# A change to a kernel

A Trainium2 kernel in raw Bass. Each change is traced through the code before it is run; then its result is given, and at the end why.

## The inputs

From the reference program:

~~~python
kernel_name = 'mk_lm_tower_d1_tok_ids2048_r4_2ecb7e'
~~~

The reference program's inputs, by name, type and shape:

~~~text
x: int32 [16, 128]
L0_tok_W: float32 [32000, 512]
L0_tok_delta_values: float32 [32768]
L0_tok_token_indices: int32 [64]
L0_attn_w_q: float32 [512, 512]
L0_attn_w_k: float32 [128, 512]
L0_attn_w_v: float32 [128, 512]
L0_attn_w_o: float32 [512, 512]
L0_ffn_gate_weight: float32 [64, 512]
L0_ffn_w_gate: float32 [64, 512, 192]
L0_ffn_w_up: float32 [64, 512, 192]
L0_ffn_w_down: float32 [64, 192, 512]
~~~

## The kernel

This version passes the check below. Parts that the changes do not touch are left out, as marked.

~~~python
from contextlib import ExitStack
import concourse.bass as bass
from concourse import mybir
P = 128
F32 = mybir.dt.float32
BF16 = mybir.dt.bfloat16
I32 = mybir.dt.int32
U32 = mybir.dt.uint32
ALU = mybir.AluOpType
ACT = mybir.ActivationFunctionType
X = mybir.AxisListType.X
EPS = 1e-5
MASK = float(2.0 ** 100)
FAR = float(2 ** 22)
SLOTS = 4
class Chain:
    def __init__(self, eng, sem):
        self.eng, self.sem, self.count = eng, sem, 0
    def mark(self, ins):
        ins.then_inc(self.sem, 1)
        self.count += 1
    def wait(self):
        self.eng.wait_ge(self.sem, self.count)
    def restart(self):
        self.wait()
        self.eng.sem_clear(self.sem)
        self.count = 0
def hold(eng, sem, value, held):
    eng.wait_ge(sem, value)
    eng.sem_inc(held, 1)
def dedup_moe_lm_tower(nc, x, tok_w, tok_delta, tok_idx, w_q, w_k, w_v, w_o, gate_w, w_gate, w_up, w_down, out):
    B, S = x.shape
    VOCAB, D = tok_w.shape
    NTRAIN = tok_idx.shape[0]
    KVD = w_k.shape[0]
    E, _, I = w_gate.shape
    TOPK = 8
    DH = 16
    H = D // DH
    G = KVD // DH
    R = H // G
    C = D // P
    IC, IP = 2, I // 2
    ROWS = B * S
    NCH = ROWS // P + 1
    HALVES = G // 4
    PAIRS = (ROWS * TOPK // P + E) // 2
    TILES = 2 * PAIRS + 8
    assert S == P and C == 4 and R == 4 and G == 8 and H * DH == D
    xn_dram = nc.dram_tensor("xn_rows", (ROWS + P, D), F32).ap()
    y_dram = nc.dram_tensor("y_rows", (ROWS + P, D), F32).ap()
    list_dram = nc.dram_tensor("expert_lists", (NCH * P * E, 2), I32).ap()
    list_rows = list_dram.rearrange("(c r e) t -> r c (e t)", r=P, e=E)
    with ExitStack() as ctx:
        def sb(name, shape, dt=F32):
            return ctx.enter_context(nc.sbuf_tensor(name, shape, dt))
        def sem(name):
            return ctx.enter_context(nc.semaphore(name))
        bank = [ctx.enter_context(nc.psum_tensor(f"bank{i}", [P, 512], F32)) for i in range(8)]
        ident = sb("ident", [P, P])
        earlier = sb("earlier", [P, P])
        earlier_b = sb("earlier_b", [P, P], BF16)
        upto = sb("upto", [P, P], BF16)
        later = sb("later", [P, P])
        ones = sb("ones", [P, P])
        ones_b = sb("ones_b", [P, P], BF16)
        col = sb("col", [P, 256])
        row = sb("row", [P, 1])
        tile_starts = sb("tile_starts", [P, 16])
        zeros = sb("zeros", [P, D])
        pad_list = sb("pad_list", [P, E, 2], I32)
        wq_nat = sb("wq_nat", [P, C, D])
        wo_nat = sb("wo_nat", [P, C, D])
        wkv_nat = sb("wkv_nat", [P, 2, D])
        gw_nat = sb("gw_nat", [E, D])
        delta_nat = sb("delta_nat", [P, C, NTRAIN])
        wqT = sb("wqT", [P, C, D])
        woT = sb("woT", [P, C, D])
        wkvT = sb("wkvT", [P, C, 2 * KVD])
        gwT = sb("gwT", [P, C, E])
        delta = sb("delta", [NTRAIN, D])
        ids_row_i = sb("ids_row_i", [P, ROWS], I32)
        ids_col_i = sb("ids_col_i", [P, B], I32)
        train_i = sb("train_i", [P, NTRAIN], I32)
        ids_col = sb("ids_col", [P, B])
        train = sb("train", [P, NTRAIN])
        scratch = sb("scratch", [P, ROWS])
        same = sb("same", [P, ROWS])
        times = sb("times", [P, B])
        seen = sb("seen", [P, B])
        first = sb("first", [P, B])
        rank_in_seq = sb("rank_in_seq", [P, B])
        distinct = sb("distinct", [P, B])
        keep = sb("keep", [P, B])
        fill = sb("fill", [P, B + 1])
        skips = sb("skips", [P, B])
        offset = sb("offset", [P, B])
        slot_of = sb("slot_of", [P, B])
        first_slot = sb("first_slot", [P, B])
        chosen = sb("chosen", [P, B])
        rep_slot = sb("rep_slot", [P, B], I32)
        attrs = sb("attrs", [P, B, 4], BF16)
        low = sb("low", [P, B], I32)
        high = sb("high", [P, B], I32)
        ntiles_i = sb("ntiles_i", [1, 1], I32)
        pick = sb("pick", [P, B, P], BF16)
        rec = sb("rec", [P, 4])
        id_f = sb("id_f", [P, 1])
        id_i = sb("id_i", [P, 1], I32)
        seq_is = sb("seq_is", [P, B])
        valid_next = sb("valid_next", [P, 1])
        valid_now = sb("valid_now", [P, 1])
# ... lines 113 to 130 left out
        qT = sb("qT", [P, HALVES, R, P])
        kT = ids_row_i[:, 0:HALVES * 4 * P].bitcast(F32).rearrange("p (f i t) -> p f i t", f=HALVES, i=4)
        negmax = sb("negmax", [P, G, 4])
        probs = sb("probs", [P, 2, 4, P])
# ... lines 135 to 156 left out
        dest_f = sb("dest_f", [P, TOPK])
        dest = sb("dest", [P, TOPK], I32)
        list_rec = sb("list_rec", [P, TOPK, 2], I32)
        my_slot = sb("my_slot", [P, 1])
        lists = sb("lists", [P, NCH * E, 2], I32)
        count_e = sb("count_e", [E, 1])
        more = sb("more", [E, 16])
# ... lines 164 to 170 left out
        t_col = sb("t_col", [1, TILES])
        t_slot = sb("t_slot", [1, TILES], I32)
        total_i = sb("total_i", [1, 1], I32)
        tab_col = sb("tab_col", [1, TILES], I32)
        tab_exp = sb("tab_exp", [1, TILES], I32)
        tab_slot = sb("tab_slot", [1, TILES], I32)
        tab_upto = sb("tab_upto", [1, E], I32)
        tab_pairs = sb("tab_pairs", [1, 1], I32)
        wgu = sb("wgu", [P, SLOTS, 2, C * I])
        wdn = sb("wdn", [IP, SLOTS, IC * D])
        gidx = [sb(f"gidx{u}", [P, 1], I32) for u in range(2)]
        sidx = [sb(f"sidx{u}", [P, 1], I32) for u in range(2)]
        xg = [wo_nat[:, u, :].rearrange("p (a c) -> p a c", c=C) for u in range(2)]
        xgT = [wo_nat[:, 2 + u, :].rearrange("p (c t) -> p c t", c=C) for u in range(2)]
        y = [wkv_nat[:, u, :] for u in range(2)]
        final = [wq_nat[:, u, :] for u in range(4)]
        silu = sb("silu", [P, I])
        hid = [sb(f"hid{u}", [P, IP, IC]) for u in range(2)]
        hidT = [sb(f"hidT{u}", [IP, IC, P]) for u in range(2)]
        consts = sem("consts")
        ids_in = sem("ids_in")
        weights_in = sem("weights_in")
        pads_written = sem("pads_written")
        prep_psum = sem("prep_psum")
        prep_out = sem("prep_out")
        first_ready = sem("first_ready")
        ranks_psum = sem("ranks_psum")
        chosen_ready = sem("chosen_ready")
        reps_psum = sem("reps_psum")
        ntiles_ready = sem("ntiles_ready")
        reps_ready = sem("reps_ready")
        held = sem("held")
        dve_steps = sem("dve_steps")
        act_steps = sem("act_steps")
        pool_steps = sem("pool_steps")
        pick_ready = sem("pick_ready")
        rec_psum = sem("rec_psum")
        id_ready = sem("id_ready")
        row_gathered = sem("row_gathered")
        trained_ready = sem("trained_ready")
        trainedT_psum = sem("trainedT_psum")
# ... lines 212 to 278 left out
        BY_DVE = (0, 4)
        BY_ACT = tuple(g for g in range(G) if g not in BY_DVE)
        PREP = 12
        block = ctx.enter_context(nc.Block())
        @block.sync
        def _(sp):
            sp.sem_inc(rows_stored, 16)
            sp.sem_inc(h2_stored, 16)
            sp.dma_start(ids_col_i[:, :], x.rearrange("b s -> s b"), allow_slow_non_contiguous=True).then_inc(ids_in, 16)
            sp.dma_start(ids_row_i[:, :], x.rearrange("(o b) s -> o (b s)", o=1).broadcast_to([P, ROWS])).then_inc(ids_in, 16)
            sp.dma_start(train_i[:, :], tok_idx.rearrange("(o n) -> o n", o=1).broadcast_to([P, NTRAIN])).then_inc(ids_in, 16)
            sp.dma_start(delta_nat[:, :, :], tok_delta.rearrange("(c p n) -> p c n", c=C, p=P)).then_inc(weights_in, 16)
            sp.dma_start(wq_nat[:, :, :], w_q.rearrange("(c p) d -> p c d", p=P)).then_inc(weights_in, 16)
            sp.dma_start(wkv_nat[:, 0, :], w_k).then_inc(weights_in, 16)
            sp.dma_start(wkv_nat[:, 1, :], w_v).then_inc(weights_in, 16)
            sp.dma_start(wo_nat[:, :, :], w_o.rearrange("(c p) d -> p c d", p=P)).then_inc(weights_in, 16)
            sp.dma_start(gw_nat[:, :], gate_w).then_inc(weights_in, 16)
            sp.wait_ge(consts, 1)
            sp.dma_start(list_rows, pad_list[:, :, :].rearrange("p e t -> p (e t)").unsqueeze(1)
                         .broadcast_to([P, NCH, 2 * E])).then_inc(pads_written, 16)
            for rows in (xn_dram, y_dram):
                sp.dma_start(rows.rearrange("(c p) d -> p c d", p=P), zeros[:, :].unsqueeze(1).broadcast_to([P, NCH, D])
                             ).then_inc(pads_written, 16)
            def load_expert(e, s):
                sp.dma_start(wgu[:, s, 0, :], gate_v[e]).then_inc(slot_in[s], 16)
                sp.dma_start(wgu[:, s, 1, :], up_v[e]).then_inc(slot_in[s], 16)
                sp.dma_start(wdn[:, s, :], down_v[e]).then_inc(slot_in[s], 16)
            for s in range(SLOTS):
                load_expert(s, s)
            sp.wait_ge(ntiles_ready, 1)
            ntiles = sp.value_load(ntiles_i[0:1, 0:1], min_val=1, max_val=B)
            sp.wait_ge(pads_written, 48)
            with sp.Fori(0, ntiles) as n:
                sp.wait_ge(h2_ready, n + 1)
                sp.dma_start(y_dram[bass.ts(n, P), :], h2[:, :]).then_inc(h2_stored, 16)
                sp.wait_ge(xn2_ready, n + 1)
                sp.dma_start(xn_dram[bass.ts(n, P), :], xn[:, :]).then_inc(rows_stored, 16)
            def landed(turn, s):
                sp.wait_ge(slot_in[s], turn * 48)
                sp.sem_inc(expert_in, 1)
            sp.wait_ge(table_ready, 1)
            for s in range(2):
                landed(1, s)
            with sp.Fori(0, E // SLOTS - 1) as r:
                for s in range(SLOTS):
                    landed(r + 1 + (s + 2) // SLOTS, (s + 2) % SLOTS)
                    done = sp.value_load(tab_upto[0:1, bass.ds(r * SLOTS + s, 1)], min_val=1, max_val=TILES)
                    sp.wait_ge(y_psum, done)
                    load_expert((r + 1) * SLOTS + s, s)
            for s in range(2, SLOTS):
                landed(E // SLOTS, s)
            for b in range(B):
                sp.wait_ge(final_in[b % 4], 16 * (b // 4 + 1))
                sp.dma_start(out_v[b], final[b % 4]).then_inc(final_out[b % 4], 16)
            for u in range(4):
                sp.wait_ge(final_out[u], 16 * (B // 4))
        @block.gpsimd
        def _(pool):
# ... lines 337 to 339 left out
            iota = nc.gpsimd.iota
            kw = dict(allow_small_or_imprecise_dtypes=True)
            steps.mark(nc.gpsimd.memset(ones[:, :], 1.0))
            steps.mark(nc.gpsimd.memset(ones_b[:, :], 1.0))
            steps.mark(nc.gpsimd.memset(zeros[:, :], 0.0))
            steps.mark(nc.gpsimd.memset(pad_list[:, :, :], 0))
# ... lines 346 to 372 left out
            def gather_rows(t):
                hold(pool, id_ready, t + 1, held)
                nc.gpsimd.indirect_dma_start(w_row[:, :], None, tok_w, bass.IndirectOffsetOnAxis(ap=id_i[:, 0:1], axis=0),
                                             bounds_check=VOCAB - 1, oob_is_err=False).then_inc(row_gathered, 16)
            def inverse_root(k):
                pool.wait_ge(var_ready, k)
                nc.gpsimd.tensor_tensor(rstd[:, :], var_eps[:, :], minus_half[:, :], ALU.pow).then_inc(rstd_ready, 1)
            def scatter_lists(ks):
                for k in ks:
                    nc.gpsimd.indirect_dma_start(list_flat, bass.IndirectOffsetOnAxis(ap=dest[:, k:k + 1], axis=0),
                                                 list_rec[:, k, :], None, bounds_check=NCH * P * E - 1,
                                                 oob_is_err=False).then_inc(lists_scattered, 16)
            def lists_done(k):
                pool.wait_ge(lists_scattered, k * (16 * TOPK) + 16 * TOPK)
                pool.sem_inc(lists_free, 1)
            gather_rows(0)
            inverse_root(1)
            pool.wait_ge(pads_written, 48)
            with pool.Fori(0, ntiles) as n:
                gather_rows(n + 1)
# ... lines 393 to 399 left out
            lists_done(ntiles)
            pool.dma_start(lists[:, :, :].rearrange("p (c e) t -> p c (e t)", c=NCH), list_rows).then_inc(in_turn, 16)
            pool.wait_ge(table_ready, 1)
            pairs = pool.value_load(tab_pairs[0:1, 0:1], min_val=1, max_val=PAIRS)
# ... lines 404 to 406 left out
            def column(g):
                return pool.value_load(tab_col[0:1, bass.ds(g, 1)], min_val=0, max_val=NCH * E - 1)
            def gather(g, u):
                c = column(g)
                steps.mark(nc.gpsimd.tensor_copy(gidx[u][:, :], lists[:, bass.ds(c, 1), 0]))
                steps.wait()
                nc.gpsimd.indirect_dma_start(xg[u].rearrange("p a c -> p (a c)"), None, xn_dram,
                                             bass.IndirectOffsetOnAxis(ap=gidx[u][:, 0:1], axis=0),
                                             bounds_check=ROWS + P - 1, oob_is_err=False).then_inc(xg_in[u], 16)
            def scatter(g, u):
                c = column(g)
                steps.mark(nc.gpsimd.tensor_copy(sidx[u][:, :], lists[:, bass.ds(c, 1), 0]))
                steps.wait()
                nc.gpsimd.indirect_dma_start(y_dram, bass.IndirectOffsetOnAxis(ap=sidx[u][:, 0:1], axis=0), y[u],
                                             None, bounds_check=ROWS + P - 1, oob_is_err=True,
                                             compute_op=ALU.add).then_inc(in_turn, 16)
# ... lines 423 to 440 left out
            for u in range(2):
                hold(pool, xg_in[u], pairs * 16 + 32 - 16 * u, held)
            pool.wait_ge(reps_ready, 1)
            for b in range(B):
                if b >= 4:
                    pool.wait_ge(final_out[b % 4], 16 * (b // 4))
                nc.gpsimd.indirect_dma_start(final[b % 4], None, y_dram,
                                             bass.IndirectOffsetOnAxis(ap=rep_slot[:, b:b + 1], axis=0),
                                             bounds_check=ROWS + P - 1, oob_is_err=False).then_inc(final_in[b % 4], 16)
        @block.scalar
        def _(act):
# ... lines 452 to 462 left out
            def embed_delta(t):
                act.wait_ge(trainedT_psum, t + 1)
                nc.scalar.copy(trainedT[:, :], bank[3][0:NTRAIN, 128:256]).then_inc(trainedT_ready, 1)
            def embed_transposed(t):
                act.wait_ge(xn1T_psum, t + 1)
                nc.scalar.copy(xn1T.rearrange("p c t -> p (c t)"), bank[3][:, :]).then_inc(xn1T_ready, 1)
            def queries(t):
                act.wait_ge(q_psum, t + 1)
                for f in range(HALVES):
                    last = nc.scalar.mul(q_pad[:, f, :, :, 0:DH], bank[2][:, f * 256:f * 256 + 256]
                                         .rearrange("p (i r d) -> p r i d", r=R, d=DH), DH ** -0.5)
                last.then_inc(q_ready, 1)
            def keys_values(t):
                act.wait_ge(kv_psum, t + 1)
                nc.scalar.mul(v_aug[:, :, 0:DH], bank[0][:, KVD:2 * KVD].rearrange("p (g d) -> p g d", d=DH), rec[:, 2:3])
                nc.scalar.mul(v_aug[:, :, DH], ones[:, 0:G], rec[:, 2:3])
                for f in range(HALVES):
                    last = nc.scalar.copy(k_pad[:, f, :, 0:DH], bank[0][:, f * 64:f * 64 + 64]
                                          .rearrange("p (i d) -> p i d", d=DH))
                last.then_inc(kv_ready, 1)
            def transposed_queries(t):
                act.wait_ge(qkT_psum, t + 1)
                for f in range(HALVES):
                    nc.scalar.copy(qT[:, f, :, :].rearrange("p r t -> p (r t)"), bank[f][:, :]).then_inc(qT_ready, 1)
                nc.scalar.copy(h[:, :], h_next).then_inc(h_ready, 1)
            def transposed_probs(n, g):
                act.wait_ge(probsT_psum, n * G + g + 1)
                nc.scalar.copy(probsT[:, g % 2, :, :].rearrange("p r t -> p (r t)"), bank[4 + g % 2][:, :]
                               ).then_inc(probsT_act, 1)
# ... lines 492 to 523 left out
            def transposed_rows(g, u):
                act.wait_ge(xgT_psum, g + 1)
                nc.scalar.copy(xgT[u].rearrange("p c t -> p (c t)"), bank[u][:, :]).then_inc(xgT_ready, 1)
            def silu_gate(g, u, after=True):
                if after:
                    act.wait_ge(hid_ready, g)
                act.wait_ge(gu_psum, g + 1)
                nc.scalar.activation(silu[:, :], bank[2 + u][:, 0:I], ACT.Silu).then_inc(silu_ready, 1)
# ... lines 532 to 540 left out
        def _(dve):
            steps = Chain(dve, dve_steps)
            dve.sem_inc(y_ready, 2)
            step, wait = steps.mark, steps.wait
            ts, tt, stt, red = (nc.vector.tensor_scalar, nc.vector.tensor_tensor, nc.vector.scalar_tensor_tensor,
                                nc.vector.tensor_reduce)
            dve.wait_ge(ids_in, 48)
            for raw, ids in ((ids_row_i, scratch), (ids_col_i, ids_col), (train_i, train)):
                step(ts(ids[:, :], raw[:, :], 0.0, float(VOCAB), ALU.is_lt, ALU.mult))
                wait()
                step(tt(ids[:, :], ids[:, :], raw[:, :], ALU.add))
                wait()
                if ids is not train:
                    step(ts(ids[:, :], ids[:, :], float(VOCAB - 1), 0.0, ALU.min, ALU.max))
                    wait()
            dve.wait_ge(consts, 1)
            same_v = same[:, :].rearrange("p (b j) -> p b j", b=B)
            ids_v = scratch[:, :].rearrange("p (b j) -> p b j", b=B)
            step(tt(same_v, ids_v, ids_col[:, :].unsqueeze(2).broadcast_to([P, B, S]), ALU.is_equal))
            wait()
            step(red(times[:, :], same_v, X, ALU.add))
            step(tt(ids_v, same_v, later[:, :].unsqueeze(1).broadcast_to([P, B, S]), ALU.mult))
            wait()
            step(nc.vector.tensor_copy(attrs[:, :, 2], times[:, :]))
            step(red(seen[:, :], ids_v, X, ALU.add))
            wait()
            ts(first[:, :], seen[:, :], 0.0, None, ALU.is_equal).then_inc(first_ready, 1)
            step(nc.vector.tensor_copy(ids_col_i[:, :], ids_col[:, :]))
            wait()
            step(ts(low[:, :], ids_col_i[:, :], 255, None, ALU.bitwise_and))
            step(ts(high[:, :], ids_col_i[:, :], 8, None, ALU.logical_shift_right))
            wait()
            step(nc.vector.tensor_copy(attrs[:, :, 0], high[:, :]))
            step(nc.vector.tensor_copy(attrs[:, :, 1], low[:, :]))
            step(ts(attrs[:, :, 3], col[:, 0:B], 1.0, None, ALU.add))
            step(nc.vector.memset(kT, 0.0))
            dve.wait_ge(ranks_psum, 1)
            step(nc.vector.tensor_copy(rank_in_seq[:, :], bank[7][:, 0:B]))
            step(nc.vector.tensor_copy(distinct[:, :], bank[7][:, 64:64 + B]))
            step(nc.vector.memset(fill[:, 0:1], 0.0))
            wait()
            for b in range(B):
                step(ts(keep[:, b:b + 1], distinct[:, b:b + 1], fill[:, b:b + 1], float(P), ALU.add, ALU.is_le))
                wait()
                step(stt(out=fill[:, b + 1:b + 2], in0=fill[:, b:b + 1], scalar=keep[:, b:b + 1],
                         in1=distinct[:, b:b + 1], op0=ALU.mult, op1=ALU.add))
                wait()
            step(ts(keep[:, :], keep[:, :], -1.0, 1.0, ALU.mult, ALU.add))
            wait()
            step(nc.vector.tensor_tensor_scan(skips[:, :], keep[:, :], zeros[:, 0:B], 0.0, ALU.add, ALU.add))
            wait()
            ins = ts(ntiles_i[0:1, 0:1], skips[0:1, B - 1:B], 1.0, None, ALU.add)
            ins.then_inc(ntiles_ready, 1)
            step(stt(out=offset[:, :], in0=skips[:, :], scalar=float(P), in1=fill[:, 1:B + 1], op0=ALU.mult, op1=ALU.add))
            wait()
            step(tt(offset[:, :], offset[:, :], distinct[:, :], ALU.subtract))
            wait()
            step(tt(slot_of[:, :], offset[:, :], rank_in_seq[:, :], ALU.add))
            wait()
            tt(chosen[:, :], slot_of[:, :], first[:, :], ALU.mult).then_inc(chosen_ready, 1)
            step(stt(out=first_slot[:, :], in0=slot_of[:, :], scalar=1.0, in1=first[:, :], op0=ALU.add, op1=ALU.mult))
            wait()
            step(ts(first_slot[:, :], first_slot[:, :], -1.0, None, ALU.add))
            dve.wait_ge(ntiles_ready, 1)
            ntiles = dve.value_load(ntiles_i[0:1, 0:1], min_val=1, max_val=B)
            dve.wait_ge(prep_out, PREP)
            steps.restart()
            def pick_tokens(t):
                tt(pick[:, :, :], first_slot[:, :].unsqueeze(2).broadcast_to([P, B, P]),
                   col[:, 0:P].unsqueeze(1).broadcast_to([P, B, P]), ALU.is_equal).then_inc(pick_ready, 1)
                dve.wait_ge(pick_ready, t + 1)
                step(ts(first_slot[:, :], first_slot[:, :], -float(P), None, ALU.add))
            def embed_ids(t):
                dve.wait_ge(rec_psum, t + 1)
                step(nc.vector.tensor_copy(rec[:, :], bank[3][:, 0:4]))
                wait()
                step(stt(out=id_f[:, :], in0=rec[:, 0:1], scalar=256.0, in1=rec[:, 1:2], op0=ALU.mult, op1=ALU.add))
                wait()
                nc.vector.tensor_copy(id_i[:, :], id_f[:, :]).then_inc(id_ready, 1)
                ts(trained[:, 0:NTRAIN], train[:, :], id_f[:, 0:1], None, ALU.is_equal).then_inc(trained_ready, 1)
            def embed_sequences():
                step(ts(seq_is[:, :], col[:, 1:B + 1], rec[:, 3:4], None, ALU.is_equal))
                step(nc.vector.tensor_copy(valid_now[:, :], valid_next[:, :]))
                wait()
                step(ts(k_pad[:, :, :, DH:32].rearrange("p f i d -> p (f i) d"),
                        seq_is[:, :].unsqueeze(1).broadcast_to([P, G, B]), -1.0, None, ALU.add))
                step(ts(q_pad[:, :, :, :, DH:32].rearrange("p f r i d -> p (f r i) d"),
                        seq_is[:, :].unsqueeze(1).broadcast_to([P, H, B]), MASK, None, ALU.mult))
                step(ts(valid_next[:, :], rec[:, 2:3], 0.0, None, ALU.is_gt))
            def moments(src):
                step(nc.vector.bn_stats(stats[:, :], src))
                wait()
                step(nc.vector.bn_aggr(mv[:, :], stats[:, :]))
                wait()
                ts(var_eps[:, :], mv[:, 1:2], EPS, None, ALU.add).then_inc(var_ready, 1)
            def normalise(dst, src, k, ready):
                dve.wait_ge(rstd_ready, k)
                ts(dst, src, mv[:, 0:1], rstd[:, 0:1], ALU.subtract, ALU.mult).then_inc(ready, 1)
            def embed_rows(t):
                dve.wait_ge(row_gathered, t * 16 + 16)
                dve.wait_ge(delta_psum, t + 1)
                step(tt(h_next, w_row[:, :], bank[3][:, :], ALU.add))
                wait()
                moments(h_next)
            def transposed_keys(t):
                dve.wait_ge(qkT_psum, t + 1)
                for f in range(HALVES):
                    for i in range(4):
                        last = nc.vector.tensor_copy(kT[i * 32:i * 32 + 32, f, i, :],
                                                     bank[2][i * 32:i * 32 + 32, f * P:(f + 1) * P])
                    last.then_inc(kT_ready, 1)
            def route_top(k):
                dve.wait_ge(lexp_ready, k + 1)
                step(nc.vector.reciprocal(lrec[:, :], lsum[:, :]))
                wait()
                step(ts(score[:, :], lexp[:, :], lrec[:, 0:1], None, ALU.mult))
                wait()
                step(nc.vector.max(top[:, :], score[:, :]))
                wait()
                step(nc.vector.max_index(top_i[:, :], top[:, :], score[:, :]))
                step(red(topsum[:, :], top[:, :], X, ALU.add))
                wait()
                step(nc.vector.reciprocal(toprec[:, :], topsum[:, :]))
                step(nc.vector.tensor_copy(top_f[:, :], top_i[:, :]))
                wait()
            def route_mask(k):
                step(tt(is_e[:, :, :], col[:, 0:E].unsqueeze(1).broadcast_to([P, TOPK, E]),
                        top_f[:, :].unsqueeze(2).broadcast_to([P, TOPK, E]), ALU.is_equal))
                wait()
                step(red(mask[:, :], is_e[:, :, :].rearrange("p k e -> p e k"), X, ALU.add))
                wait()
                ts(mask_b[:, :], mask[:, :], valid[:, 0:1], None, ALU.mult).then_inc(mask_ready, 1)
            def route_ranks(k):
                dve.wait_ge(rank_psum, k + 1)
                step(tt(rank[:, :], taken[:, :], bank[7][:, 0:E], ALU.add))
                wait()
                step(tt(taken[:, :], taken[:, :], bank[7][:, E:2 * E], ALU.add))
            def route_lists(k):
                step(tt(picked[:, :, :], is_e[:, :, :], rank[:, :].unsqueeze(1).broadcast_to([P, TOPK, E]), ALU.mult))
                step(ts(far[:, :], valid[:, :], -FAR, FAR, ALU.mult, ALU.add))
                wait()
                step(red(rank_k[:, :], picked[:, :, :], X, ALU.add))
                wait()
                step(stt(out=dest_f[:, :], in0=rank_k[:, :], scalar=float(E), in1=top_f[:, :], op0=ALU.mult, op1=ALU.add))
                wait()
                dve.wait_ge(lists_free, k + 1)
                step(ts(dest[:, :], dest_f[:, :], far[:, 0:1], None, ALU.add))
                step(nc.vector.tensor_copy(list_rec[:, :, 0], my_slot[:, :].broadcast_to([P, TOPK])))
                step(ts(list_rec[:, :, 1].bitcast(F32), top[:, :], toprec[:, 0:1], None, ALU.mult))
                step(nc.vector.tensor_copy(valid[:, :], valid_now[:, :]))
                wait()
                ts(my_slot[:, :], my_slot[:, :], float(P), None, ALU.add).then_inc(list_ready, 1)
            pick_tokens(0)
            embed_ids(0)
            embed_sequences()
            pick_tokens(1)
            embed_rows(0)
            normalise(xn1, h_next, 1, xn1_ready)
            transposed_keys(0)
            dve.wait_ge(kv_ready, 1)
            embed_ids(1)
            steps.restart()
            with dve.Fori(0, ntiles) as n:
                def row_max(g):
                    dve.wait_ge(scores_psum, n * G + g + 1)
                    step(red(negmax[:, g, :], bank[g % 3][:, :].rearrange("p (i k) -> p i k", i=4), X, ALU.max))
                    wait()
                    ts(negmax[:, g, :], negmax[:, g, :], -1.0, None, ALU.mult).then_inc(max_ready, 1)
                for g in range(3):
                    row_max(g)
# ... lines 711 to 735 left out
                for f in range(HALVES):
                    o = bank[6 + f][:, 0:16 * 17].rearrange("p (h d) -> p h d", d=17)
                    last = tt(attn[:, f * 16:f * 16 + 16, :], o[:, :, 0:DH],
                              rden[:, f * 16:f * 16 + 16].unsqueeze(2).broadcast_to([P, 16, DH]), ALU.mult)
                last.then_inc(attn_ready, 1)
                pick_tokens(n + 2)
                dve.wait_ge(proj_psum, n + 1)
                dve.wait_ge(h2_stored, n * 16 + 16)
                tt(h2[:, :], h[:, :], bank[5][:, :], ALU.add).then_inc(h2_ready, 1)
                dve.wait_ge(h2_ready, n + 1)
                moments(h2[:, :])
# ... lines 747 to 753 left out
                wait()
                ts(lmax[:, :], lmax[:, :], -1.0, None, ALU.mult).then_inc(lmax_ready, 1)
                steps.restart()
            route_top(ntiles)
            route_mask(ntiles)
# ... lines 759 to 765 left out
            wait()
            step(red(tiles_e[:, :], more[:, :], X, ALU.add))
            wait()
            ts(tiles_eb[:, :], tiles_e[:, :], 1.0, None, ALU.max).then_inc(tiles_ready, 1)
# ... lines 770 to 778 left out
            wait()
            step(ts(t_end[:, :], t_exp[:, :], float(E), None, ALU.is_ge))
            step(tt(t_col[:, :], col[0:1, 0:TILES], t_used[:, :], ALU.subtract))
            step(ts(tab_pairs[:, :], total_i[:, :], 1, None, ALU.logical_shift_right))
            wait()
            step(stt(out=t_col[:, :], in0=t_col[:, :], scalar=float(E), in1=t_exp[:, :], op0=ALU.mult, op1=ALU.add))
            step(ts(t_exp[:, :], t_exp[:, :], float(E - 1), None, ALU.min))
            wait()
            step(ts(t_used[:, :], t_end[:, :], -1.0, 1.0, ALU.mult, ALU.add))
            step(nc.vector.tensor_copy(t_slot[:, :], t_exp[:, :]))
            step(ts(tab_exp[:, :], t_exp[:, :], 1.0, None, ALU.add))
            wait()
            step(tt(t_col[:, :], t_col[:, :], t_used[:, :], ALU.mult))
            step(ts(tab_slot[:, :], t_slot[:, :], SLOTS - 1, None, ALU.bitwise_and))
            wait()
            stt(out=tab_col[:, :], in0=t_end[:, :], scalar=float((NCH - 1) * E), in1=t_col[:, :], op0=ALU.mult,
                op1=ALU.add).then_inc(table_ready, 1)
            dve.wait_ge(reps_psum, 1)
            nc.vector.tensor_copy(rep_slot[:, :], bank[6][:, 0:B]).then_inc(reps_ready, 1)
            dve.wait_ge(table_ready, 1)
            dve.wait_ge(in_turn, 16)
            pairs = dve.value_load(tab_pairs[0:1, 0:1], min_val=1, max_val=PAIRS)
            def gate(g, u):
                c = dve.value_load(tab_col[0:1, bass.ds(g, 1)], min_val=0, max_val=NCH * E - 1)
                dve.wait_ge(silu_ready, g + 1)
                stt(out=hid[u][:, :, :].rearrange("p a c -> p (a c)"), in0=bank[2 + u][:, I:2 * I],
                    scalar=lists[:, bass.ds(c, 1), 1].bitcast(F32), in1=silu[:, :], op0=ALU.mult,
                    op1=ALU.mult).then_inc(hid_ready, 1)
            gate(0, 0)
            steps.restart()
            with dve.Fori(0, pairs) as m:
                for u in range(2):
                    g = m * 2 + u
                    dve.wait_ge(hidT_psum, g + 1)
                    nc.vector.tensor_copy(hidT[u][:, :, :].rearrange("p c t -> p (c t)"),
                                          bank[4 + u][0:IP, 0:IC * P]).then_inc(hidT_ready, 1)
                    gate(g + 1, 1 - u)
                    dve.wait_ge(y_free, g + 1)
                    dve.wait_ge(y_psum, g + 1)
                    nc.vector.tensor_copy(y[u], bank[6 + u][:, :]).then_inc(y_ready, 1)
                steps.restart()
        @block.tensor
        def _(pe):
            mm, tr = nc.tensor.matmul, nc.tensor.transpose
            pe.wait_ge(consts, 1)
            groups = [[(delta_nat[:, c, :], NTRAIN, c * P) for c in range(C)]]
            groups += [[(wq_nat[:, r, c * P:(c + 1) * P], P, r * P) for r in range(C)] for c in range(C)]
            groups += [[(wkv_nat[:, s, c * P:(c + 1) * P], P, (c % 2) * 2 * P + s * P) for c in (2 * i, 2 * i + 1)
                        for s in range(2)] for i in range(2)]
            groups += [[(wo_nat[:, r, c * P:(c + 1) * P], P, r * P) for r in range(C)] for c in range(C)]
            groups += [[(gw_nat[:, c * P:(c + 1) * P], P, c * E) for c in range(C)]]
            pe.wait_ge(weights_in, 96)
            for i, pieces in enumerate(groups):
                if i >= 4:
                    pe.wait_ge(prep_out, i - 3)
                for src, rows, at in pieces:
                    k = src.shape[0]
                    last = tr(bank[i % 4][0:rows, at:at + k], src, ident[0:k, 0:k])
                last.then_inc(prep_psum, 1)
            pe.wait_ge(first_ready, 1)
            mm(bank[7][:, 0:B], earlier[:, :], first[:, :], start=True, stop=True)
            mm(bank[7][:, 64:64 + B], ones[:, :], first[:, :], start=True, stop=True).then_inc(ranks_psum, 1)
            pe.wait_ge(ntiles_ready, 1)
            ntiles = pe.value_load(ntiles_i[0:1, 0:1], min_val=1, max_val=B)
            pe.wait_ge(prep_out, PREP)
            def embed_records(t):
                pe.wait_ge(pick_ready, t + 1)
                for b in range(B):
                    last = mm(bank[3][:, 0:4], pick[:, b, :], attrs[:, b, :], start=(b == 0), stop=(b == B - 1))
                last.then_inc(rec_psum, 1)
            def embed_trained(t):
                pe.wait_ge(trained_ready, t + 1)
                tr(bank[3][:, 128:256], trained[:, :], ident[:, :]).then_inc(trainedT_psum, 1)
            def embed_delta(t):
                pe.wait_ge(trainedT_ready, t + 1)
                mm(bank[3][:, :], trainedT[:, :], delta[:, :], start=True, stop=True).then_inc(delta_psum, 1)
            def transpose_rows(src, dst):
                for c in range(C):
                    last = tr(dst[:, c * P:(c + 1) * P], src[:, c * P:(c + 1) * P], ident[:, :])
                return last
            def embed_transposed(t):
                pe.wait_ge(xn1_ready, t + 1)
                transpose_rows(xn1, bank[3]).then_inc(xn1T_psum, 1)
            def queries(t, chunks):
                if chunks[0] == 0:
                    pe.wait_ge(xn1T_ready, t + 1)
                for c in chunks:
                    last = mm(bank[2][:, :], xn1T[:, c, :], wqT[:, c, :], start=(c == 0), stop=(c == C - 1))
                if c == C - 1:
                    last.then_inc(q_psum, 1)
            def keys_values(t):
                for c in range(C):
                    last = mm(bank[0][:, 0:2 * KVD], xn1T[:, c, :], wkvT[:, c, :], start=(c == 0), stop=(c == C - 1))
                last.then_inc(kv_psum, 1)
            def transpose_queries(t):
                pe.wait_ge(q_ready, t + 1)
                pe.wait_ge(kv_ready, t + 1)
                for f in range(HALVES):
                    for r in range(R):
                        tr(bank[f][:, r * P:(r + 1) * P], q_pad[:, f, r, :, :].rearrange("p i d -> p (i d)"), ident[:, :])
                    last = tr(bank[2][:, f * P:(f + 1) * P], k_pad[:, f, :, :].rearrange("p i d -> p (i d)"), ident[:, :])
                last.then_inc(qkT_psum, 1)
            def list_ranks(k):
                pe.wait_ge(mask_ready, k + 1)
                mm(bank[7][:, 0:E], earlier_b[:, :], mask_b[:, :], start=True, stop=True)
                mm(bank[7][:, E:2 * E], ones_b[:, :], mask_b[:, :], start=True, stop=True).then_inc(rank_psum, 1)
            embed_records(0)
            embed_trained(0)
# ... lines 887 to 892 left out
            with pe.Fori(0, ntiles) as n:
                pe.wait_ge(qT_ready, n * 2 + 2)
                pe.wait_ge(kT_ready, n * 2 + 2)
                def scores(g):
                    f, r = g // R, g % R
                    mm(bank[g % 3][:, :], qT[:, f, r, :], kT[:, f, :, :].rearrange("p i t -> p (i t)"),
                       start=True, stop=True).then_inc(scores_psum, 1)
                def transpose_probs(g):
                    pe.wait_ge(probs_ready, n * G + g + 1)
                    for i in range(4):
                        last = tr(bank[4 + g % 2][:, i * P:(i + 1) * P], probs[:, g % 2, i, :], ident[:, :])
                    last.then_inc(probsT_psum, 1)
# ... lines 905 to 908 left out
                for g in range(G):
# ... lines 910 to 922 left out
                    for i in range(4):
                        hd = i * R + r
                        last = mm(bank[6 + f][:, hd * 17:hd * 17 + 17], probsT[:, g % 2, i, :], v_aug[:, f * 4 + i, :],
                                  start=True, stop=True)
                    if g == 6:
                        embed_transposed(n + 1)
# ... lines 929 to 934 left out
                for c in range(C):
                    last = mm(bank[5][:, :], xnT[:, c, :], woT[:, c, :], start=(c == 0), stop=(c == C - 1))
                last.then_inc(proj_psum, 1)
                queries(n + 1, (3,))
# ... lines 939 to 944 left out
                for c in range(C):
                    last = mm(bank[5][:, 0:E], xnT[:, c, :], gwT[:, c, :], start=(c == 0), stop=(c == C - 1))
                last.then_inc(logits_psum, 1)
            list_ranks(ntiles)
            hold(pe, list_ready, ntiles + 1, held)
            hold(pe, qT_ready, ntiles * 2 + 2, held)
            tr(bank[0][0:E, 0:P], taken[:, :], ident[:, :]).then_inc(counts_psum, 1)
            pe.wait_ge(tiles_ready, 1)
            mm(bank[1][0:E, 0:1], upto[0:E, 0:E], tiles_eb[:, :], start=True, stop=True).then_inc(upto_psum, 1)
            pe.wait_ge(past_ready, 1)
            mm(bank[2][0:1, 0:TILES], ones_b[0:E, 0:1], past[:, :], start=True, stop=True)
            mm(bank[3][0:1, 0:TILES], tiles_eb[:, :], past[:, :], start=True, stop=True)
            mm(bank[4][0:1, 0:1], ones_b[0:E, 0:1], tiles_eb[:, :], start=True, stop=True)
            mm(bank[5][0:1, 0:E], tiles_eb[:, :], upto[0:E, 0:E], start=True, stop=True).then_inc(table_psum, 1)
            pe.wait_ge(chosen_ready, 1)
            for b in range(B):
                last = mm(bank[6][:, b:b + 1], same[:, b * S:(b + 1) * S], chosen[:, b:b + 1], start=True, stop=True)
            last.then_inc(reps_psum, 1)
            pe.wait_ge(table_ready, 1)
            pairs = pe.value_load(tab_pairs[0:1, 0:1], min_val=1, max_val=PAIRS)
            def transpose_gathered(g, u, turn):
                pe.wait_ge(xg_in[u], turn * 16)
                for c in range(C):
                    last = tr(bank[u][:, c * P:(c + 1) * P], xg[u][:, :, c], ident[:, :])
                last.then_inc(xgT_psum, 1)
            def slot_of_tile(g):
                return pe.value_load(tab_slot[0:1, bass.ds(g, 1)], min_val=0, max_val=SLOTS - 1)
            def expert_of_tile(g):
                return pe.value_load(tab_exp[0:1, bass.ds(g, 1)], min_val=1, max_val=E)
            def gate_up(g, u, slot, need):
                pe.wait_ge(expert_in, need)
                pe.wait_ge(xgT_ready, g + 1)
                for c in range(C):
                    last = mm(bank[2 + u][:, 0:2 * I], xgT[u][:, c, :],
                              wgu[:, bass.ds(slot, 1), :, c * I:(c + 1) * I].rearrange("p o w i -> p (o w) i"),
                              start=(c == 0), stop=(c == C - 1))
                last.then_inc(gu_psum, 1)
# ... lines 982 to 984 left out
            with pe.Fori(0, pairs) as m:
                for u in range(2):
# ... lines 987 to 997 left out
                    for c in range(IC):
                        last = mm(bank[6 + u][:, :], hidT[u][:, c, :],
                                  wdn[:, bass.ds(slot, 1), c * D:(c + 1) * D].rearrange("p o n -> p (o n)"),
                                  start=(c == 0), stop=(c == IC - 1))
                    last.then_inc(y_psum, 1)
_INS = ['x', 'L0_tok_W', 'L0_tok_delta_values', 'L0_tok_token_indices', 'L0_attn_w_q', 'L0_attn_w_k', 'L0_attn_w_v',
        'L0_attn_w_o', 'L0_ffn_gate_weight', 'L0_ffn_w_gate', 'L0_ffn_w_up', 'L0_ffn_w_down']
_OUTS = [((16, 128, 512), 'float32')]
build = dedup_moe_lm_tower
def kernel(**inputs):
# ... lines 1008 to 1013 left out
    for name in _INS:
        a = _np.ascontiguousarray(inputs[name])
        arrays[f"in_{name}_dram"] = a
        args.append(nc.dram_tensor(f"in_{name}_dram", a.shape, _mybir.dt.from_np(a.dtype), kind="ExternalInput").ap())
    for i, (shape, dtype) in enumerate(_OUTS):
        dt = _mybir.dt.from_np(_np.dtype(dtype))
        args.append(nc.dram_tensor(f"out_{i}_dram", shape, dt, kind="ExternalOutput").ap())
# ... lines 1021 to 1024 left out
~~~

## The check

Each version is built for the chip and then run in the instruction-level simulator with its race detector on. The run must end, and the outputs must be finite and agree with the reference within bounds. A version can fail by a data race, a semaphore race, a deadlock, NaN or inf, wrong values, a read of memory that it has not written, or a refusal by the build. The simulator fills memory that was never written with NaN and refuses most reads of bytes that still belong to an earlier tile.

## Change 1, to the kernel above

~~~diff
--- before.py
+++ after.py
@@ -293,12 +293,16 @@
             sp.dma_start(wkv_nat[:, 1, :], w_v).then_inc(weights_in, 16)
             sp.dma_start(wo_nat[:, :, :], w_o.rearrange("(c p) d -> p c d", p=P)).then_inc(weights_in, 16)
             sp.dma_start(gw_nat[:, :], gate_w).then_inc(weights_in, 16)
+            def fill_rows(rows):
+                sp.dma_start(rows.rearrange("(c p) d -> p c d", p=P), zeros[:, :].unsqueeze(1).broadcast_to([P, NCH, D])
+                             ).then_inc(pads_written, 16)
             sp.wait_ge(consts, 1)
             sp.dma_start(list_rows, pad_list[:, :, :].rearrange("p e t -> p (e t)").unsqueeze(1)
                          .broadcast_to([P, NCH, 2 * E])).then_inc(pads_written, 16)
-            for rows in (xn_dram, y_dram):
-                sp.dma_start(rows.rearrange("(c p) d -> p c d", p=P), zeros[:, :].unsqueeze(1).broadcast_to([P, NCH, D])
-                             ).then_inc(pads_written, 16)
+            fill_rows(y_dram)
+            sp.wait_ge(row_gathered, 16)
+            fill_rows(xn_dram)
+            sp.wait_ge(row_gathered, 32)
             def load_expert(e, s):
                 sp.dma_start(wgu[:, s, 0, :], gate_v[e]).then_inc(slot_in[s], 16)
                 sp.dma_start(wgu[:, s, 1, :], up_v[e]).then_inc(slot_in[s], 16)
@@ -573,7 +577,6 @@
             step(nc.vector.tensor_copy(attrs[:, :, 0], high[:, :]))
             step(nc.vector.tensor_copy(attrs[:, :, 1], low[:, :]))
             step(ts(attrs[:, :, 3], col[:, 0:B], 1.0, None, ALU.add))
-            step(nc.vector.memset(kT, 0.0))
             dve.wait_ge(ranks_psum, 1)
             step(nc.vector.tensor_copy(rank_in_seq[:, :], bank[7][:, 0:B]))
             step(nc.vector.tensor_copy(distinct[:, :], bank[7][:, 64:64 + B]))
@@ -604,7 +607,6 @@
             dve.wait_ge(ntiles_ready, 1)
             ntiles = dve.value_load(ntiles_i[0:1, 0:1], min_val=1, max_val=B)
             dve.wait_ge(prep_out, PREP)
-            steps.restart()
             def pick_tokens(t):
                 tt(pick[:, :, :], first_slot[:, :].unsqueeze(2).broadcast_to([P, B, P]),
                    col[:, 0:P].unsqueeze(1).broadcast_to([P, B, P]), ALU.is_equal).then_inc(pick_ready, 1)
@@ -694,6 +696,7 @@
             embed_ids(0)
             embed_sequences()
             pick_tokens(1)
+            step(nc.vector.memset(kT, 0.0))
             embed_rows(0)
             normalise(xn1, h_next, 1, xn1_ready)
             transposed_keys(0)
~~~

### Trace

1. Hunks in order.
 - Hunk 1 (SP): adds `fill_rows`. The y_dram fill now comes first, then `wait_ge(row_gathered, 16)`, the xn_dram fill and `wait_ge(row_gathered, 32)`. Touches pads_written, row_gathered, zeros.
 - Hunk 2 (DVE): removes the early `memset(kT, 0.0)`; kT aliases ids_row_i.
 - Hunk 3 (DVE): removes `steps.restart()` after `dve.wait_ge(prep_out, PREP)`. This touches dve_steps and the Python count.
 - Hunk 4 (DVE): adds `step(memset(kT, 0.0))` between `pick_tokens(1)` and `embed_rows(0)`.

2. Can the row_gathered waits on SP close a cycle? Value 16 comes from `gather_rows(0)`, which pool issues before `pool.wait_ge(pads_written, 48)` and which needs id_ready 1. DVE's `embed_ids(0)` gives that from rec_psum 1, and its visible predecessors need ids_in, consts and weights_in, all issued by SP earlier. Then the xn fill brings pads_written to 48 (list 16, y 32, xn 48) and pool enters its loop. At n=0, `gather_rows(1)` needs id_ready 2 from `embed_ids(1)`, after `embed_rows(0)`, `transposed_keys(0)` and kv_ready 1. None of the printed steps waits on slot_in or on an SP store. Lines 887-892 and 393-399 are left out; the gather stands before the latter. No cycle appears.

3. Can different increments meet the 16 or 32? `gather_rows(1)` is issued after id_ready 2, which DVE raises only after its own `wait_ge(row_gathered, 16)`. `gather_rows(2)` needs id_ready 3; DVE's embed_ids for that turn is in left-out loop lines, but SP's `wait_ge` with a partial mix would need gather 2 in flight before gather 1 landed. `h_next` for turn 1 uses w_row, so the order presumably matches turn 0. Nothing printed shows a mix.

4. Do the fills precede row traffic? SP still has `wait_ge(pads_written, 48)` before its loop stores xn_dram rows, and pool waits for 48 too. The full count means all three fills landed. Closed.

5. Moved memset: who still reads ids_row_i? The printed reader is the first `ts`/`tt` pair, followed by `wait()`, long before. The first writer of kT afterwards is `transposed_keys(0)`. In between, `embed_rows(0)` does `step(tt(h_next...))`, then `wait()`, whose count includes the memset. PE reads kT only after kT_ready 2. Operand: an fp32 SBUF view on VectorE, as it had before the move. Closed.

6. Removed restart: `restart` is `self.wait()`, then `sem_clear`, then `count = 0`. Dropping the clear is harmless: the semaphore and the Python count go on together until the restart after `embed_ids(1)`. But the `wait()` goes too. Which step did it cover?

7. The last step before it is `step(ts(first_slot[:, :], first_slot[:, :], -1.0, None, ALU.add))`, with no `wait()` after it. DVE then does `wait_ge(ntiles_ready, 1)`, a value_load and `wait_ge(prep_out, PREP)`. Next, `pick_tokens(0)` runs `tt(pick..., first_slot[:, :]...)`, reading all 16 columns of first_slot.

8. Does another wait order this pair? ntiles_ready was raised by the earlier `ts(ntiles_i...)`, before offset was even computed, so it does not cover the -1 step. prep_out counts evacuations of the weight transposes. The printed DVE stream up to here raises no prep_out, so 12 is reached without this step. The value_load reads ntiles_i, not first_slot. The dve_steps semaphore is next waited on inside `embed_ids(0)`, after the read.

9. Does queue order on DVE suffice? The Trainium skill's VectorE page states that the DRAIN does not make a same-engine read-after-write safe and that a consecutive reader can see stale bytes; a semaphore is needed. The kernel itself waits on pick_ready before rewriting first_slot, and on h2_ready before its own `moments(h2)`. So write and read of first_slot are unordered, on every schedule.

10. For turn 1: `pick_tokens(0)` ends with a first_slot step, and the waits in `embed_ids(0)` cover it before `pick_tokens(1)`. That pair is ordered; only turn 0 is exposed.

11. Weighing: the SP reordering, the semaphore counts and the moved memset close on printed lines. The lost wait leaves first_slot written and read with nothing between, before any output depends on it. The forecast is a data race reported at `pick_tokens(0)`; stale values would be only its consequence.

Verdict before the run: it fails with a data race (chance of passing: 5 in 100).

### Result

The version failed with a data race.

~~~text
RaceCondition: Single-core race (core 0)
READ(first_slot) without proper synchronization with prior op WRITE(first_slot) which is DVE instruction #64, but this READ is only synchronized with DVE instructions through #63.
Prior Instruction I-1045 : DVE TensorScalarPtr wait:S[dve_steps]>=60 out=[dt.float32@first_slot_set:[[16, 128], [1, 16]]] in=[dt.float32@first_slot_set:[[16, 128], [1, 16]], -1] op0=AluOpType.add reverse0=False op1=AluOpType.bypass reverse1=False apply_transpose=False is_tensor_scalar_addr=False is_scalar_tensor_tensor=False is_tensor_tensor_scan=False negate_second_output=False  update:S[dve_steps]++1
Current Instruction I-1057 : DVE TensorTensor wait:S[prep_out]>=12 out=[dt.bfloat16@pick_set:[[2048, 128], [1, 2048]]] in=[dt.float32@first_slot_set:[[16, 128], [1, 16], [0, 128]], dt.float32@col_set:[[256, 128], [0, 16], [1, 128]]] op=AluOpType.is_equal  update:S[pick_ready]++1
~~~

## Trying a fix

Steps 6 to 9 found this fault. I-1045 is the -1.0 step on `first_slot`, DVE instruction #64, whose increment takes dve_steps from 60 to 61; I-1057 is the `tt` of `pick_tokens(0)`, held only by prep_out 12. The repair owes a wait for 61; the clear may stay removed.

~~~diff
--- before.py
+++ after.py
@@ -608,4 +608,5 @@
             ntiles = dve.value_load(ntiles_i[0:1, 0:1], min_val=1, max_val=B)
             dve.wait_ge(prep_out, PREP)
+            wait()
             def pick_tokens(t):
                 tt(pick[:, :, :], first_slot[:, :].unsqueeze(2).broadcast_to([P, B, P]),
~~~

The added `wait()` asks for the running count, 61, so the last write of `first_slot` is complete before `pick_tokens(0)` reads it. Without the clear, the semaphore and the Python count keep rising together until the restart after `embed_ids(1)`. The wait needs only DVE's own issued steps, so it closes no cycle. The remaining risk is a second fault hidden in the fill order, the waits on row_gathered or the moved memset; the printed lines order all three. Chance of passing: 90 in 100.

The patched version passed the check.

The run confirms that ordering the write of `first_slot` before its read removes the race; the patched version was not run on a chip. The patch cures the fault and gives up only the removal of the wait; the clear stays removed. "the printed lines order all three" is too strong: for `gather_rows(2)` the rise of id_ready to 3 lies in left-out loop lines, so that part was a guess.

## Why change 1 failed

The Trainium skill's VectorE page gives the deciding rule: the DRAIN does not make a same-engine read-after-write safe. Before the change, `steps.restart()` protected the pair, because its first act is `self.wait()`.

A chip may therefore read a stale `first_slot` and pick wrong tokens. The value load and the `prep_out` wait may hide that in time but do not order it; not run.

The trace in hindsight. Step 6 decided it by asking what the removed `wait()` covered, and steps 7 to 9 followed that to the write and the read. Step 2 is false in one detail: `consts` is not issued by SP, which itself stops at `sp.wait_ge(consts, 1)` before its fills. That wait was there before the change, so the slip does not touch the verdict.

Step 3 rested on left-out loop lines ("presumably matches turn 0"), and step 2 named left-out lines without being able to check them. The patched version keeps the SP fills, the `row_gathered` waits and the moved `memset`, and it passed with them together; no run tested any of them alone. The trace named no second fault, and the run showed none.

To carry over. When a change removes a helper that clears a semaphore, check whether the helper also waits, and find every write on that engine that no other wait covers, and the next access to the same bytes. A VectorE read of bytes that VectorE wrote still needs a wait that covers the write, whichever semaphore carries it, or an explicit drain.
